# A change to a kernel

A Trainium2 kernel in raw Bass. Each change is traced through the code before it is run; then its result is given, and at the end why.

## The inputs

The reference program's inputs, by name, type and shape:

~~~text
r_dense_features: float32 [2048, 128]
ids: int32 [2048, 26]
tbl_0: float32 [1000, 128]
tbl_1: float32 [12500, 128]
tbl_2: float32 [12500, 128]
tbl_3: float32 [12500, 128]
tbl_4: float32 [12500, 128]
tbl_5: float32 [1000, 128]
tbl_6: float32 [1250, 128]
tbl_7: float32 [125000, 128]
tbl_8: float32 [1250, 128]
tbl_9: float32 [1000, 128]
tbl_10: float32 [1000, 128]
tbl_11: float32 [1000, 128]
tbl_12: float32 [12500, 128]
tbl_13: float32 [1000, 128]
tbl_14: float32 [1250, 128]
tbl_15: float32 [1250, 128]
tbl_16: float32 [1250, 128]
tbl_17: float32 [1000, 128]
tbl_18: float32 [1000, 128]
tbl_19: float32 [1000, 128]
tbl_20: float32 [12500, 128]
tbl_21: float32 [1250, 128]
tbl_22: float32 [1000, 128]
tbl_23: float32 [12500, 128]
tbl_24: float32 [1250, 128]
tbl_25: float32 [1000, 128]
W_top1: float32 [607, 512]
b_top1: float32 [512]
W_top2: float32 [512, 256]
b_top2: float32 [256]
W_top3: float32 [256, 1]
~~~

## The kernel

This version passes the check below. Lines that stand in the diff are not repeated here, as marked.

~~~python
from contextlib import ExitStack
import concourse.bass as bass
from concourse import mybir
F32 = mybir.dt.float32
F32R = mybir.dt.float32r
I32 = mybir.dt.int32
U32 = mybir.dt.uint32
ALU = mybir.AluOpType
ACT = mybir.ActivationFunctionType
P = 128
SUB = 128
UNIT = 2 * SUB
HOT = (0, 5, 9, 10, 11, 13, 17)
# ... lines 14 to 20 stand in the diff
ZP = NPAIR // ZCH
# ... lines 22 to 31 stand in the diff
    for a in range(NF):
        for b in range(a + 1, NF):
            at[a, b] = k
            k += 1
    return [at[min(ORDER[n], ORDER[m]), max(ORDER[n], ORDER[m])] for n in range(NF) for m in range(n + 1, NF)]
def pair_runs():
    runs, at = [], 0
    for n in range(NF - 1):
        m, left = n, NF - 1 - n
        while left:
            k = min(left, ZP - at % ZP)
            runs.append((n, m, at // ZP, at % ZP, k))
            at, m, left = at + k, m + k, left - k
    return runs
RUNS = pair_runs()
# ... lines 47 to 52 stand in the diff
    B, D = dense.shape
# ... lines 54 to 60 stand in the diff
    TP = tables[HOT[0]].shape[0] // NCH
    assert TP * NCH == tables[HOT[0]].shape[0] and D == P
    HC = NCH // 2
    PIECES = 2 * NHOT
    scratch = nc.dram_tensor("gram_scratch", [2, NF - 1, NF - 1, UNIT], F32, kind="Internal").ap()
    with ExitStack() as ctx:
        def sb(name, shape, dt=F32):
            return ctx.enter_context(nc.sbuf_tensor(name, shape, dt))
        def ps(name, shape, dt=F32):
            return ctx.enter_context(nc.psum_tensor(name, shape, dt))
        def sem(name):
            return ctx.enter_context(nc.semaphore(name))
# ... lines 73 to 95 stand in the diff
        ident_zero, ident_ready, rownum_ready = sem("ident_zero"), sem("ident_ready"), sem("rownum_ready")
        pad_ready = sem("pad_ready")
        w_loaded = sem("w_loaded")
        w1_merged = sem("w1_merged")
# ... lines 100 to 106 stand in the diff
        turned_ready, turned_taken = sem("turned_ready"), sem("turned_taken")
        onehot_ready, onehot_used = sem("onehot_ready"), sem("onehot_used")
        sum_ready, sum_taken = sem("sum_ready"), sem("sum_taken")
        quads_ready, quads_taken_v, quads_taken_s = sem("quads_ready"), sem("quads_taken_v"), sem("quads_taken_s")
        gram_stored = sem("gram_stored")
        z_loaded = [sem("z_loaded0"), sem("z_loaded1")]
        y_free = sem("y_free")
        def stage(t):
            per_buffer = SUB * SLOT // (NCH * D)
# ... lines 116 to 165 stand in the diff
                sp.dma_start(stage(t), tables[HOT[t]].rearrange("(p c) d -> p (c d)", c=NCH)).then_inc(staged[t], 16)
            sp.dma_start(w1[:, 0, :], W1[0:P, :]).then_inc(w_loaded, 16)
            sp.dma_start(w1_tail[:, :], W1[P + NPAIR:2 * P + NPAIR, :]).then_inc(w_loaded, 16)
            sp.dma_start(w1[0:ZP, 1:1 + ZCH, :], W1[P:P + NPAIR, :].rearrange("(c p) n -> p c n", p=ZP)
                         ).then_inc(w_loaded, 16)
            sp.dma_start(w2[:, :, :], W2.rearrange("(c p) n -> p c n", p=P)).then_inc(w_loaded, 16)
# ... lines 172 to 182 stand in the diff
            pool.wait_ge(ident_zero, 1)
            nc.gpsimd.affine_select(out=ident[:, :], in_=ident[:, :], compare_op=ALU.not_equal, fill=1.0, base=0,
# ... lines 185 to 301 stand in the diff
            nc.vector.memset(feats[:, 0:2, :, NF:SLOT], 0.0).then_inc(pad_ready, 1)
            for t in range(NHOT):
                dve.wait_ge(hi_ready, t + 1)
                nc.vector.tensor_tensor(hot_lo[0:TP, t, :, :].rearrange("p c d -> p (c d)"), stage(t),
                                        hot_hi[0:TP, t, :, :].rearrange("p c d -> p (c d)").bitcast(F32),
# ... lines 307 to 397 stand in the diff
    import concourse.bacc as bacc
    from concourse.bass_utils import run_bass_kernel_spmd as run
    nc = bacc.Bacc("TRN2", target_bir_lowering=False, num_devices=1)
    arrays = {}
    def given(name, a):
        a = np.ascontiguousarray(a)
        arrays[name] = a
        return nc.dram_tensor(name, a.shape, mybir.dt.from_np(a.dtype), kind="ExternalInput").ap()
    B = inputs["r_dense_features"].shape[0]
    dense = given("dense", inputs["r_dense_features"])
    ids = given("ids", inputs["ids"])
    ids_by_table = given("ids_by_table", np.asarray(inputs["ids"]).T[list(HOT)])
    tables = [given(f"table{t}", inputs[f"tbl_{t}"]) for t in range(NTAB)]
    W1 = np.asarray(inputs["W_top1"])
    order = list(range(P)) + pair_rows() + list(range(P + NPAIR, 2 * P + NPAIR))
    W1 = given("W1", W1[order])
    W2 = given("W2", inputs["W_top2"])
    b1, b2, W3 = (given(n, np.asarray(inputs[n]).reshape(-1, P).T) for n in ("b_top1", "b_top2", "W_top3"))
    out = nc.dram_tensor("out", [B, 1], F32, kind="ExternalOutput").ap()
    dlrm(nc, dense, ids, ids_by_table, tables, W1, b1, W2, b2, W3, out)
    return run(nc, [arrays], core_ids=[0]).results[0]["out"]
~~~

## The check

Each version is built for the chip and then run in the instruction-level simulator with its race detector on. The run must end, and the outputs must be finite and agree with the reference within bounds. A version can fail by a data race, a semaphore race, a deadlock, NaN or inf, wrong values, a read of memory that it has not written, or a refusal by the build. The simulator fills memory that was never written with NaN and refuses most reads of bytes that still belong to an earlier tile. The race detector takes semaphore waits and drains, with what follows from them, as order. Queue order serves between TensorE's matmuls and transposes, except in the row-tile case below; on another engine it does not order a compute instruction's write after an earlier compute instruction's read, whatever the distance. It also counts as data races, when nothing orders them, two engines on one PSUM bank and 32-partition quadrant, reads included; two matmuls from different row tiles of one tiling mode into one bank and quadrant; and two Pool instructions in which different Q7 cores both read or both write the same 16 partitions, the cores being counted from each operand's start partition. A wait on an engine's compute instruction covers its earlier compute instructions. Most reads of SBUF or PSUM bytes last written under another tensor's name are refused, padding included.

## Change 1, to the kernel above

~~~diff
--- before.py
+++ after.py
@@ -14,7 +14,7 @@
 NTAB = 26
 NF = NTAB + 1
 COLD = tuple(t for t in range(NTAB) if t not in HOT)
-ORDER = (0,) + tuple(1 + t for t in COLD) + tuple(1 + t for t in HOT)
+ORDER = tuple(1 + t for t in COLD) + (0,) + tuple(1 + t for t in HOT)
 NCOLD, NHOT = len(COLD), len(HOT)
 NPAIR = NF * (NF - 1) // 2
 ZCH = 3
@@ -22,10 +22,14 @@
 PB = 4
 BATCHES = [list(range(k, min(k + PB, NCOLD + 1))) for k in range(0, NCOLD + 1, PB)]
 NB = len(BATCHES)
+DENSE = NCOLD
+COLD_IN = [len([f for f in b if f != DENSE]) for b in BATCHES]
 SLOT = 32
 QUADS = SUB // 4
 GQ = 8
 GB = QUADS // GQ
+STEP = ("T0 G0 G1 L0 T1 G2 G3 T2 L1 L2 T3 G4 G5 T4 G6 G7 T5 L3 L4 T6 L5 D0 H0 T7 H1 H2 H3 "
+        "T8 L6 H4 H5 T9 H6").split()
 LOW = NF // 2
 def pair_rows():
     at, k = {}, P
@@ -47,6 +51,14 @@
 def reached(eng, semaphore, value):
     if not isinstance(value, int) or value > 0:
         eng.wait_ge(semaphore, value)
+def items(kinds):
+    return [(x[0], int(x[1:])) for x in STEP if x[0] in kinds]
+def sum_items(kinds):
+    n, out = 0, []
+    for kind, k in items(kinds):
+        out.append((kind, k, n))
+        n += kind in "LDH"
+    return out
 def settle(eng, passed):
     eng.sem_inc(passed, 1)
 def dlrm(nc, dense, ids, ids_by_table, tables, W1, b1, W2, b2, W3, out):
@@ -54,7 +66,9 @@
     H1, H2 = W2.shape
     O1, O2 = H1 // P, H2 // P
     NU = B // UNIT
-    GROUPS = O1 + O2 + 1
+    GROUPS = 1 + O1 + O2 + 1
+    assert items("T") == [("T", k) for k in range(2 * NB)] and items("G") == [("G", k) for k in range(2 * GB)]
+    assert items("L") == [("L", k) for k in range(NHOT)] and items("DH") == [("D", 0)] + [("H", k) for k in range(GROUPS - 1)]
     CH = {t: -(-tables[t].shape[0] // P) for t in HOT}
     assert len(set(CH.values())) == 1
     NCH = CH[HOT[0]]
@@ -73,23 +87,26 @@
         ident = sb("ident", [P, P])
         row_number = sb("row_number", [P, NCH])
         w1 = sb("w1", [P, 1 + ZCH, H1])
-        w1_tail = sb("w1_tail", [P, H1])
         w2 = sb("w2", [P, O1, H2])
         w3 = sb("w3", [P, O2])
         bias1 = sb("bias1", [P, O1])
         bias2 = sb("bias2", [P, O2])
         hot_hi = sb("hot_hi", [P, NHOT, NCH, D], F32R)
         hot_lo = sb("hot_lo", [P, NHOT, NCH, D], F32R)
-        ids_sb = sb("ids_sb", [P, 2, 2, NTAB], I32)
+        all_ids = sb("all_ids", [P, 2 * NU, NTAB], I32)
+        ids_now = sb("ids_now", [P, 2, NTAB], I32)
         rows = sb("rows", [P, 2, 1 + NCOLD, D])
         hot_ids = sb("hot_ids", [P, NHOT, UNIT], I32)
-        onehot = sb("onehot", [P, 2, HC, UNIT], F32R)
+        onehot = sb("onehot", [P, 2, 2, HC, UNIT], F32R)
         feats = sb("feats", [P, 4, SUB, SLOT])
         gram = sb("gram", [P, NF - 1, SUB])
         z = sb("z", [P, 2, ZCH, UNIT])
+        dense_rows = sb("dense_rows", [P, 2, D])
+        dense_t = sb("dense_t", [P, UNIT])
         h1 = sb("h1", [P, O1, UNIT])
         h2 = sb("h2", [P, O2, UNIT])
         y = sb("y", [1, UNIT])
+        w1_tail = h1[:, :, :].rearrange("p c n -> p (c n)")[:, 0:H1]
         turned = ps("turned", [P, 2, PB, P])
         sums = ps("sums", [P, 2, 2 * UNIT])
         quads = ps("quads", [P, 2, GQ, P])
@@ -100,7 +117,8 @@
         staged = [sem(f"staged{t}") for t in range(NHOT)]
         hi_ready, hot_ready = sem("hi_ready"), sem("hot_ready")
         sp_passed, pool_passed = sem("sp_passed"), sem("pool_passed")
-        ids_loaded = [sem("ids_loaded0"), sem("ids_loaded1")]
+        ids_loaded, ids_ready = sem("ids_loaded"), sem("ids_ready")
+        mlp_dense_loaded = sem("mlp_dense_loaded")
         dense_loaded = [sem(f"dense_loaded{a}") for a in range(2)]
         rows_loaded = [[sem(f"rows_loaded{a}_{k}") for k in range(NB)] for a in range(2)]
         hot_ids_loaded = sem("hot_ids_loaded")
@@ -116,50 +134,52 @@
             at = t % per_buffer * NCH * D
             return feats[0:TP, 2 + t // per_buffer, :, :].rearrange("p s f -> p (s f)")[:, at:at + NCH * D]
         def sums_before(u):
+            if isinstance(u, int) and u == 0:
+                return NHOT
             return 2 * NHOT + (NHOT + GROUPS) * (u - 1)
         def features(q, first, count):
             return feats[:, q, :, first:first + count].rearrange("p s f -> p f s")
         block = ctx.enter_context(nc.Block())
         @block.sync
         def _(sp):
-            def load_ids(u, par):
+            def load_hot_ids(u):
                 reached(sp, onehot_ready, PIECES * u)
                 settle(sp, sp_passed)
                 sp.dma_start(hot_ids[0:TP, :, :],
                              ids_by_table[0:NHOT, bass.ds(u * UNIT, UNIT)].unsqueeze(0).to_broadcast([TP, NHOT, UNIT])
                              ).then_inc(hot_ids_loaded, 16)
-                for k in range(NB):
-                    for a in range(2):
-                        reached(sp, rows_loaded[a][k], 16 * sum(f > 0 for f in BATCHES[k]) * (u - 1))
-                    settle(sp, sp_passed)
-                sp.dma_start(ids_sb[:, par, :, :],
-                             ids[bass.ds(u * UNIT, UNIT), :].rearrange("(a p) f -> p a f", p=P)
-                             ).then_inc(ids_loaded[par], 16)
             def load_dense(u, a):
-                reached(sp, turned_ready, 2 * NB * u - 2 * NB + a * NB + 1)
+                reached(sp, turned_ready, 2 * NB * u - 2 * NB + (a + 1) * NB)
                 settle(sp, sp_passed)
-                sp.dma_start(rows[:, a, 0, :], dense[bass.ds(u * UNIT + a * SUB, SUB), :]
+                sp.dma_start(rows[:, a, DENSE, :], dense[bass.ds(u * UNIT + a * SUB, SUB), :]
                              ).then_inc(dense_loaded[a], 16)
-            def step(u, par, j, more):
-                if more:
-                    load_ids(u + 1, 1 - par)
-                if not isinstance(u, int) or u > 0:
+            def load_mlp_dense(u):
+                sp.wait_ge(sum_ready, sums_before(u + 1))
+                settle(sp, sp_passed)
+                sp.dma_start(dense_rows[:, :, :], dense[bass.ds(u * UNIT, UNIT), :].rearrange("(a p) d -> p a d", p=P)
+                             ).then_inc(mlp_dense_loaded, 16)
+            def step(u, par, first=False, last=False):
+                if not first:
+                    load_mlp_dense(u - 1)
+                if not last:
+                    load_hot_ids(u + 1)
+                if not first:
                     sp.wait_ge(sum_ready, sums_before(u))
-                    settle(sp, sp_passed)
                 for a in range(2):
-                    if more:
-                        load_dense(u + 1, a)
-                    reached(sp, quads_taken_v, 2 * GB * u + (a + 1) * GB)
-                    reached(sp, quads_taken_s, 2 * GB * u + (a + 1) * GB)
+                    sp.wait_ge(quads_taken_v, 2 * GB * u + (a + 1) * GB)
+                    sp.wait_ge(quads_taken_s, 2 * GB * u + (a + 1) * GB)
                     settle(sp, sp_passed)
                     for n0, n1 in ((0, LOW), (LOW, NF - 1)):
                         sp.dma_start(scratch[par, n0:n1, n0:, a * SUB:(a + 1) * SUB], gram[n0:n1, n0:, :]
                                      ).then_inc(gram_stored, 16)
+                    if not last:
+                        load_dense(u + 1, a)
                 sp.wait_ge(gram_stored, 64 * u + 64)
                 settle(sp, sp_passed)
-                for n, m, c, p, k in RUNS:
+                for n, m, c, p, k in RUNS[::2] if last else RUNS:
                     sp.dma_start(z[p:p + k, par, c, :], scratch[par, n, m:m + k, :]).then_inc(z_loaded[par], 16)
-            load_ids(0, 0)
+            sp.dma_start(all_ids[:, :, :], ids.rearrange("(t p) f -> p t f", p=P)).then_inc(ids_loaded, 16)
+            load_hot_ids(0)
             load_dense(0, 0)
             load_dense(0, 1)
             for t in range(NHOT):
@@ -172,11 +192,11 @@
             sp.dma_start(w3[:, :], W3).then_inc(w_loaded, 16)
             sp.dma_start(bias1[:, :], b1).then_inc(w_loaded, 16)
             sp.dma_start(bias2[:, :], b2).then_inc(w_loaded, 16)
-            step(0, 0, 0, True)
+            step(0, 0, first=True)
             with sp.Fori(0, (NU - 2) // 2) as i:
-                step(2 * i + 1, 1, i, True)
-                step(2 * i + 2, 0, i + 1, True)
-            step(NU - 1, 1, NU // 2 - 1, False)
+                step(2 * i + 1, 1)
+                step(2 * i + 2, 0)
+            step(NU - 1, 1, last=True)
         @block.gpsimd
         def _(pool):
             nc.gpsimd.memset(ident[:, :], 0.0).then_inc(ident_zero, 1)
@@ -185,117 +205,130 @@
                                     pattern=[[-1, P]], channel_multiplier=1).then_inc(ident_ready, 1)
             nc.gpsimd.iota(row_number[:, :], pattern=[[1, NCH]], base=0, channel_multiplier=NCH,
                            allow_small_or_imprecise_dtypes=True).then_inc(rownum_ready, 1)
-            def step(u, par, j):
-                reached(pool, ids_loaded[par], 16 * j + 16)
-                settle(pool, pool_passed)
+            def step(u):
                 for a in range(2):
+                    for k in range(NB):
+                        reached(pool, rows_loaded[a][k], 16 * COLD_IN[k] * u)
+                    nc.gpsimd.tensor_copy(ids_now[:, a, :], all_ids[:, bass.ds(2 * u + a, 1), :].squeeze(1)
+                                          ).then_inc(ids_ready, 1)
+                    pool.wait_ge(ids_ready, 2 * u + a + 1)
+                    settle(pool, pool_passed)
                     for k, batch in enumerate(BATCHES):
                         reached(pool, turned_ready, 2 * NB * u - 2 * NB + a * NB + k + 1)
                         settle(pool, pool_passed)
                         for f in batch:
-                            if f == 0:
+                            if f == DENSE:
                                 continue
-                            t = COLD[f - 1]
+                            t = COLD[f]
                             nc.gpsimd.indirect_dma_start(
                                 out=rows[:, a, f, :], out_offset=None, in_=tables[t],
-                                in_offset=bass.IndirectOffsetOnAxis(ap=ids_sb[:, par, a, t:t + 1].bitcast(U32), axis=0),
+                                in_offset=bass.IndirectOffsetOnAxis(ap=ids_now[:, a, t:t + 1].bitcast(U32), axis=0),
                             ).then_inc(rows_loaded[a][k], 16)
-            step(0, 0, 0)
-            with pool.Fori(0, (NU - 2) // 2) as i:
+            pool.wait_ge(ids_loaded, 16)
+            step(0)
+            with pool.Fori(1, NU) as u:
+                step(u)
+        @block.tensor
+        def _(pe):
+            def transposes(u, k):
+                a, b = k // NB, k % NB
+                if DENSE in BATCHES[b]:
+                    pe.wait_ge(dense_loaded[a], 16 * u + 16)
+                pe.wait_ge(rows_loaded[a][b], 16 * COLD_IN[b] * (u + 1))
+                reached(pe, turned_taken, 2 * NB * u + k - 1)
+                for n, f in enumerate(BATCHES[b]):
+                    last = nc.tensor.transpose(turned[:, k % 2, n, :], rows[:, a, f, :], ident[:, :])
+                last.then_inc(turned_ready, 1)
+            def lookup(u, par, t, n, bank):
+                reached(pe, sum_taken, n - 1)
+                for c2 in range(2):
+                    pe.wait_ge(onehot_ready, PIECES * u + 2 * t + c2 + 1)
+                    for c in range(HC):
+                        chunk = c2 * HC + c
+                        pick = onehot[0:TP, (NHOT * par + t) % 2, c2, c, :]
+                        nc.tensor.matmul(sums[:, bank, 0:UNIT], hot_hi[0:TP, t, chunk, :], pick,
+                                         start=(chunk == 0), stop=False)
+                        last = nc.tensor.matmul(sums[:, bank, 0:UNIT], hot_lo[0:TP, t, chunk, :], pick,
+                                                start=False, stop=(chunk == NCH - 1))
+                    last.then_inc(sum_ready if c2 else onehot_used, 1)
+            def products(u, par, b):
+                q = 2 * par + b // GB
+                if b == 0:
+                    pe.wait_ge(sum_taken, sums_before(u))
+                    pe.wait_ge(turned_taken, 2 * NB * (u + 1))
+                reached(pe, quads_taken_v, 2 * GB * u + b - 1)
+                reached(pe, quads_taken_s, 2 * GB * u + b - 1)
+                for g in range(GQ):
+                    s = 4 * (b % GB * GQ + g)
+                    four = feats[:, q, s:s + 4, :]
+                    last = nc.tensor.matmul(quads[:, b % 2, g, 0:4 * (NF - 1)], four.rearrange("p s f -> p (s f)"),
+                                            four[:, :, 1:NF], start=True, stop=True)
+                last.then_inc(quads_ready, 1)
+            def dense_transposes(u, n, bank):
+                pe.wait_ge(mlp_dense_loaded, 16 * u + 16)
+                pe.wait_ge(sum_taken, n - 1)
+                for a in range(2):
+                    last = nc.tensor.transpose(sums[:, bank, a * SUB:(a + 1) * SUB], dense_rows[:, a, :], ident[:, :])
+                last.then_inc(sum_ready, 1)
+            def layer_sum(u, par, j, h, n, bank):
+                if h == 0:
+                    pe.wait_ge(z_loaded[par], 16 * len(RUNS) * (j + 1))
+                if h < O1:
+                    cols = slice(h * P, (h + 1) * P)
+                    terms = [(w1[0:ZP, 1 + c, cols], z[0:ZP, par, c, :]) for c in range(ZCH)]
+                    terms.append((w1[:, 0, cols], dense_t[:, :]))
+                elif h < O1 + O2:
+                    terms = [(w2[:, c, (h - O1) * P:(h - O1 + 1) * P], h1[:, c, :]) for c in range(O1)]
+                else:
+                    terms = [(w3[:, c:c + 1], h2[:, c, :]) for c in range(O2)]
+                pe.wait_ge(sum_taken, n if h in (0, O1, O1 + O2) else n - 1)
+                for k, (lhs, rhs) in enumerate(terms):
+                    last = nc.tensor.matmul(sums[0:lhs.shape[1], bank, 0:UNIT], lhs, rhs,
+                                            start=(k == 0), stop=(k == len(terms) - 1))
+                last.then_inc(sum_ready, 1)
+            def step(u, par, j, kinds="TLGDH"):
+                for kind, k, n in sum_items(kinds):
+                    bank = (sums_before(u if isinstance(u, int) else 2 + par) + n) % 2
+                    if kind == "T":
+                        transposes(u + 1, k)
+                    elif kind == "L":
+                        lookup(u + 1, 1 - par, k, sums_before(u) + n, bank)
+                    elif kind == "G":
+                        products(u, par, k)
+                    elif kind == "D":
+                        dense_transposes(u - 1, sums_before(u) + n, bank)
+                    else:
+                        layer_sum(u - 1, 1 - par, j - 1 + par, k, sums_before(u) + n, bank)
+            pe.wait_ge(rownum_ready, 1)
+            pe.wait_ge(ident_ready, 1)
+            for t in range(NHOT):
+                pe.wait_ge(hot_ready, t + 1)
+                lookup(0, 0, t, t, t % 2)
+            for k in range(2 * NB):
+                transposes(0, k)
+            pe.wait_ge(pad_ready, 2)
+            step(0, 0, 0, "TLG")
+            pe.wait_ge(w_loaded, 16 * 7)
+            pe.wait_ge(w1_merged, 1)
+            with pe.Fori(0, (NU - 2) // 2) as i:
                 step(2 * i + 1, 1, i)
                 step(2 * i + 2, 0, i + 1)
-            step(NU - 1, 1, NU // 2 - 1)
-        @block.tensor
-        def _(pe):
-            def transposes(u, par, a):
-                for k, batch in enumerate(BATCHES):
-                    if k == 0:
-                        pe.wait_ge(dense_loaded[a], 16 * u + 16)
-                    pe.wait_ge(rows_loaded[a][k], 16 * sum(f > 0 for f in batch) * (u + 1))
-                    reached(pe, turned_taken, 2 * NB * u + a * NB + k - 1)
-                    for n, f in enumerate(batch):
-                        last = nc.tensor.transpose(turned[:, (a * NB + k) % 2, n, :], rows[:, a, f, :], ident[:, :])
-                    last.then_inc(turned_ready, 1)
-            def lookups(u, n, bank):
-                for t in range(NHOT):
-                    reached(pe, sum_taken, n + t - 1)
-                    for c2 in range(2):
-                        pe.wait_ge(onehot_ready, PIECES * u + 2 * t + c2 + 1)
-                        for c in range(HC):
-                            chunk = c2 * HC + c
-                            nc.tensor.matmul(sums[:, (bank + t) % 2, 0:UNIT], hot_hi[0:TP, t, chunk, :],
-                                             onehot[0:TP, c2, c, :], start=(chunk == 0), stop=False)
-                            last = nc.tensor.matmul(sums[:, (bank + t) % 2, 0:UNIT], hot_lo[0:TP, t, chunk, :],
-                                                    onehot[0:TP, c2, c, :], start=False, stop=(chunk == NCH - 1))
-                        last.then_inc(sum_ready if c2 else onehot_used, 1)
-            def products(u, par, a):
-                q = 2 * par + a
-                pe.wait_ge(sum_taken, NHOT if isinstance(u, int) and u == 0 else sums_before(u))
-                pe.wait_ge(turned_taken, 2 * NB * u + (a + 1) * NB)
-                for b in range(GB):
-                    reached(pe, quads_taken_v, 2 * GB * u + a * GB + b - 1)
-                    reached(pe, quads_taken_s, 2 * GB * u + a * GB + b - 1)
-                    for g in range(GQ):
-                        four = feats[:, q, 4 * (b * GQ + g):4 * (b * GQ + g + 1), :]
-                        last = nc.tensor.matmul(quads[:, b % 2, g, 0:4 * (NF - 1)], four.rearrange("p s f -> p (s f)"),
-                                                four[:, :, 1:NF], start=True, stop=True)
-                    last.then_inc(quads_ready, 1)
-            def layers(u, par, j, n, bank):
-                def group(g, terms):
-                    pe.wait_ge(sum_taken, n + g - 1)
-                    for k, (lhs, rhs) in enumerate(terms):
-                        last = nc.tensor.matmul(sums[0:lhs.shape[1], (bank + g) % 2, 0:UNIT], lhs, rhs,
-                                                start=(k == 0), stop=(k == len(terms) - 1))
-                    last.then_inc(sum_ready, 1)
-                dense_t = feats[:, 2 * par:2 * par + 2, :, 0]
-                pe.wait_ge(z_loaded[par], 16 * len(RUNS) * (j + 1))
-                for o in range(O1):
-                    cols = slice(o * P, (o + 1) * P)
-                    group(o, [(w1[:, 0, cols], dense_t)]
-                          + [(w1[0:ZP, 1 + c, cols], z[0:ZP, par, c, :]) for c in range(ZCH)])
-                pe.wait_ge(sum_taken, n + O1)
-                for o in range(O2):
-                    group(O1 + o, [(w2[:, c, o * P:(o + 1) * P], h1[:, c, :]) for c in range(O1)])
-                pe.wait_ge(sum_taken, n + O1 + O2)
-                group(O1 + O2, [(w3[:, c:c + 1], h2[:, c, :]) for c in range(O2)])
-            pe.wait_ge(rownum_ready, 1)
-            pe.wait_ge(ident_ready, 1)
-            pe.wait_ge(hot_ready, NHOT)
-            lookups(0, 0, 0)
-            transposes(0, 0, 0)
-            lookups(1, NHOT, NHOT)
-            pe.wait_ge(pad_ready, 2)
-            products(0, 0, 0)
-            transposes(0, 0, 1)
-            products(0, 0, 1)
-            pe.wait_ge(w_loaded, 16 * 7)
-            pe.wait_ge(w1_merged, 1)
-            def step(u, par, j, more):
-                n, bank = sums_before(u), sums_before(par) % 2
-                transposes(u, par, 0)
-                if more:
-                    lookups(u + 1, n, bank)
-                    n, bank = n + NHOT, bank + NHOT
-                products(u, par, 0)
-                transposes(u, par, 1)
-                layers(u - 1, 1 - par, j - 1 + par, n, bank)
-                products(u, par, 1)
-            with pe.Fori(0, (NU - 2) // 2) as i:
-                step(2 * i + 1, 1, i, True)
-                step(2 * i + 2, 0, i + 1, True)
-            step(NU - 1, 1, NU // 2 - 1, False)
-            n = sums_before(NU - 1) + GROUPS
-            layers(NU - 1, 1, NU // 2 - 1, n, n)
-        def take_quads(eng, copy, taken, samples, u, a):
-            for b in range(GB):
-                eng.wait_ge(quads_ready, 2 * GB * u + a * GB + b + 1)
-                if b == 0:
-                    reached(eng, gram_stored, 64 * u + 32 * a)
-                for s in samples:
-                    block_s = quads[32 * s:32 * s + NF - 1, b % 2, :, s * (NF - 1):(s + 1) * (NF - 1)]
-                    at = 4 * b * GQ + s
-                    last = copy(gram[0:NF - 1, :, at:at + 4 * GQ - s:4], block_s.rearrange("p g m -> p m g"))
-                last.then_inc(taken, 1)
+            step(NU - 1, 1, NU // 2 - 1, "GDH")
+            for kind, k, n in sum_items("DH"):
+                n += sums_before(NU - 1) + GROUPS
+                if kind == "D":
+                    dense_transposes(NU - 1, n, n % 2)
+                else:
+                    layer_sum(NU - 1, 1, NU // 2 - 1, k, n, n % 2)
+        def take_quads(eng, copy, taken, samples, u, b):
+            eng.wait_ge(quads_ready, 2 * GB * u + b + 1)
+            if b % GB == 0:
+                reached(eng, gram_stored, 64 * u + 32 * (b // GB))
+            for s in samples:
+                block_s = quads[32 * s:32 * s + NF - 1, b % 2, :, s * (NF - 1):(s + 1) * (NF - 1)]
+                at = 4 * (b % GB) * GQ + s
+                last = copy(gram[0:NF - 1, :, at:at + 4 * GQ - s:4], block_s.rearrange("p g m -> p m g"))
+            last.then_inc(taken, 1)
         @block.vector
         def _(dve):
             nc.vector.memset(y[0:1, :], 0.0).then_inc(y_free, 16)
@@ -307,91 +340,113 @@
                                         ALU.subtract).then_inc(hot_ready, 1)
             dve.wait_ge(hot_ready, NHOT)
             nc.vector.memset(feats[:, 2:4, :, NF:SLOT], 0.0).then_inc(pad_ready, 1)
-            def make_onehots(u, n):
-                dve.wait_ge(hot_ids_loaded, 16 * u + 16)
-                for t in range(NHOT):
-                    for c2 in range(2):
-                        if c2 == 0:
-                            reached(dve, onehot_used, NHOT * u + t)
-                        else:
-                            reached(dve, sum_ready, n + t)
-                        for c in range(HC):
-                            chunk = c2 * HC + c
-                            last = nc.vector.tensor_scalar(onehot[0:TP, c2, c, :], hot_ids[0:TP, t, :],
-                                                           row_number[0:TP, chunk:chunk + 1], None, ALU.is_equal)
-                        last.then_inc(onehot_ready, 1)
-            def step(u, more):
-                if more:
-                    make_onehots(u + 1, NHOT if isinstance(u, int) and u == 0 else sums_before(u))
-                for a in range(2):
-                    take_quads(dve, nc.vector.tensor_copy, quads_taken_v, (0, 1), u, a)
+            def make_onehot(u, par, t):
+                if t == 0:
+                    dve.wait_ge(hot_ids_loaded, 16 * u + 16)
+                for c2 in range(2):
+                    reached(dve, onehot_used, NHOT * u + t - 1 + c2)
+                    for c in range(HC):
+                        chunk = c2 * HC + c
+                        last = nc.vector.tensor_scalar(onehot[0:TP, (NHOT * par + t) % 2, c2, c, :],
+                                                       hot_ids[0:TP, t, :], row_number[0:TP, chunk:chunk + 1], None,
+                                                       ALU.is_equal)
+                    last.then_inc(onehot_ready, 1)
+            def ahead():
+                order = []
+                for kind, k in items("LG"):
+                    at = len(order)
+                    if kind == "L":
+                        gs = [n for n, x in enumerate(order) if x[0] == "G"]
+                        at = gs[-1] if gs else 0
+                        while at < len(order) and order[at][0] == "L":
+                            at += 1
+                        ls = [n for n, x in enumerate(order) if x[0] == "L"]
+                        at = max(at, ls[-1] + 1 if ls else 0)
+                    order.insert(at, (kind, k))
+                return order
+            def step(u, par, kinds="LG"):
+                for kind, k in ahead():
+                    if kind == "L" and kind in kinds:
+                        make_onehot(u + 1, 1 - par, k)
+                    elif kind == "G":
+                        take_quads(dve, nc.vector.tensor_copy, quads_taken_v, (0, 1), u, k)
             dve.wait_ge(rownum_ready, 1)
-            make_onehots(0, 0)
-            step(0, True)
+            for t in range(NHOT):
+                make_onehot(0, 0, t)
             dve.wait_ge(w_loaded, 16 * 7)
-            nc.vector.tensor_tensor(w1[:, 0, :], w1[:, 0, :], w1_tail[:, :], ALU.add).then_inc(w1_merged, 1)
+            nc.vector.tensor_tensor(w1[:, 0, :], w1[:, 0, :], w1_tail, ALU.add).then_inc(w1_merged, 1)
+            step(0, 0)
             with dve.Fori(0, (NU - 2) // 2) as i:
-                step(2 * i + 1, True)
-                step(2 * i + 2, True)
-            step(NU - 1, False)
+                step(2 * i + 1, 1)
+                step(2 * i + 2, 0)
+            step(NU - 1, 1, "G")
         @block.scalar
         def _(act):
-            def take_turned(u, par, a):
-                for k, batch in enumerate(BATCHES):
-                    act.wait_ge(turned_ready, 2 * NB * u + a * NB + k + 1)
-                    nc.scalar.activation(features(2 * par + a, batch[0], len(batch)),
-                                         turned[:, (a * NB + k) % 2, 0:len(batch), :], ACT.Copy
-                                         ).then_inc(turned_taken, 1)
-            def take_lookups(u, par, n, bank):
-                for t in range(NHOT):
-                    act.wait_ge(sum_ready, n + t + 1)
-                    nc.scalar.activation(feats[:, 2 * par:2 * par + 2, :, 1 + NCOLD + t],
-                                         sums[:, (bank + t) % 2, 0:UNIT].rearrange("p (a s) -> p a s", a=2), ACT.Copy
-                                         ).then_inc(sum_taken, 1)
-            def take_layers(u, n, bank):
-                def group(g, out_ap, m, func, **more):
-                    act.wait_ge(sum_ready, n + g + 1)
-                    nc.scalar.activation(out_ap, sums[0:m, (bank + g) % 2, 0:UNIT], func, **more
-                                         ).then_inc(sum_taken, 1)
-                for o in range(O1):
-                    group(o, h1[:, o, :], P, ACT.Relu, bias=bias1[:, o:o + 1])
-                for o in range(O2):
-                    group(O1 + o, h2[:, o, :], P, ACT.Relu, bias=bias2[:, o:o + 1])
-                act.wait_ge(y_free, 16 * u + 16)
-                group(O1 + O2, y[0:1, :], 1, ACT.Copy)
-                act.wait_ge(sum_taken, n + GROUPS)
-                act.dma_start(out[bass.ds(u * UNIT, UNIT), :].rearrange("n o -> o n"), y[0:1, :]
-                              ).then_inc(y_free, 16)
-            def take_products(u, a):
-                take_quads(act, lambda o, i: nc.scalar.activation(o, i, ACT.Copy), quads_taken_s, (2, 3), u, a)
+            def take_turned(u, par, k):
+                a, batch = k // NB, BATCHES[k % NB]
+                act.wait_ge(turned_ready, 2 * NB * u + k + 1)
+                nc.scalar.activation(features(2 * par + a, batch[0], len(batch)), turned[:, k % 2, 0:len(batch), :],
+                                     ACT.Copy).then_inc(turned_taken, 1)
+            def take_lookup(par, t, n, bank):
+                act.wait_ge(sum_ready, n + 1)
+                nc.scalar.activation(feats[:, 2 * par:2 * par + 2, :, 1 + NCOLD + t],
+                                     sums[:, bank, 0:UNIT].rearrange("p (a s) -> p a s", a=2), ACT.Copy
+                                     ).then_inc(sum_taken, 1)
+            def take_dense(n, bank):
+                act.wait_ge(sum_ready, n + 1)
+                nc.scalar.activation(dense_t[:, :], sums[:, bank, 0:UNIT], ACT.Copy).then_inc(sum_taken, 1)
+            def take_layer(u, h, n, bank):
+                act.wait_ge(sum_ready, n + 1)
+                if h < O1:
+                    o, bias = h1[:, h, :], bias1[:, h:h + 1]
+                elif h < O1 + O2:
+                    o, bias = h2[:, h - O1, :], bias2[:, h - O1:h - O1 + 1]
+                else:
+                    act.wait_ge(y_free, 16 * u + 16)
+                    nc.scalar.activation(y[0:1, :], sums[0:1, bank, 0:UNIT], ACT.Copy).then_inc(sum_taken, 1)
+                    act.wait_ge(sum_taken, n + 1)
+                    act.dma_start(out[bass.ds(u * UNIT, UNIT), :].rearrange("n o -> o n"), y[0:1, :]
+                                  ).then_inc(y_free, 16)
+                    return
+                nc.scalar.activation(o, sums[:, bank, 0:UNIT], ACT.Relu, bias=bias).then_inc(sum_taken, 1)
+            def step(u, par, kinds="TLGDH"):
+                for kind, k, n in sum_items(kinds):
+                    bank = (sums_before(u if isinstance(u, int) else 2 + par) + n) % 2
+                    if kind == "T":
+                        take_turned(u + 1, 1 - par, k)
+                    elif kind == "L":
+                        take_lookup(1 - par, k, sums_before(u) + n, bank)
+                    elif kind == "G":
+                        take_quads(act, lambda o, i: nc.scalar.activation(o, i, ACT.Copy), quads_taken_s, (2, 3), u, k)
+                    elif kind == "D":
+                        take_dense(sums_before(u) + n, bank)
+                    else:
+                        take_layer(u - 1, k, sums_before(u) + n, bank)
             for t in range(NHOT):
                 act.wait_ge(staged[t], 16)
                 nc.scalar.activation(hot_hi[0:TP, t, :, :].rearrange("p c d -> p (c d)"), stage(t), ACT.Copy
                                      ).then_inc(hi_ready, 1)
-            take_lookups(0, 0, 0, 0)
-            take_turned(0, 0, 0)
+            for t in range(NHOT):
+                take_lookup(0, t, t, t % 2)
+            for k in range(2 * NB):
+                take_turned(0, 0, k)
             act.wait_ge(hot_ready, NHOT)
-            take_lookups(1, 1, NHOT, NHOT)
-            take_products(0, 0)
-            take_turned(0, 0, 1)
-            take_products(0, 1)
+            step(0, 0, "TLG")
             act.wait_ge(w_loaded, 16 * 7)
-            def step(u, par, more):
-                n, bank = sums_before(u), sums_before(par) % 2
-                take_turned(u, par, 0)
-                if more:
-                    take_lookups(u + 1, 1 - par, n, bank)
-                    n, bank = n + NHOT, bank + NHOT
-                take_products(u, 0)
-                take_turned(u, par, 1)
-                take_layers(u - 1, n, bank)
-                take_products(u, 1)
+            act.wait_ge(w1_merged, 1)
             with act.Fori(0, (NU - 2) // 2) as i:
-                step(2 * i + 1, 1, True)
-                step(2 * i + 2, 0, True)
-            step(NU - 1, 1, False)
-            n = sums_before(NU - 1) + GROUPS
-            take_layers(NU - 1, n, n)
+                step(2 * i + 1, 1)
+                step(2 * i + 2, 0)
+            step(NU - 1, 1, "GDH")
+            act.wait_ge(gram_stored, 64 * NU)
+            for n, m, c, p, k in RUNS[1::2]:
+                act.dma_start(z[p:p + k, 1, c, :], scratch[1, n, m:m + k, :]).then_inc(z_loaded[1], 16)
+            for kind, k, n in sum_items("DH"):
+                n += sums_before(NU - 1) + GROUPS
+                if kind == "D":
+                    take_dense(n, n % 2)
+                else:
+                    take_layer(NU - 1, k, n, n % 2)
             act.wait_ge(y_free, 16 * NU + 16)
 def kernel(**inputs):
     import numpy as np
~~~

### Trace

1. The hunks, in order.
- `ORDER` moves dense feature 0 from the first position to after the cold ones.
- New constants `DENSE`, `COLD_IN` and the `STEP` schedule, with helpers `items` and `sum_items`. `GROUPS` grows by one.
- Buffers: `w1_tail` becomes a view of `h1`; `ids_sb` becomes `all_ids` plus `ids_now`; `onehot` gets two slots; `dense_rows` and `dense_t` are new.
- Semaphores: `ids_loaded` becomes single; `ids_ready` and `mlp_dense_loaded` are new.
- SP: `load_hot_ids`, `load_dense`, the new `load_mlp_dense`, a new `step`; the last unit's z loads are split with ACT.
- Pool: ids are copied per half unit; one Fori from 1 to NU.
- PE, DVE and ACT follow `STEP`; a new "D" item transposes `dense_rows` into `sums` and copies it to `dense_t`.

2. Constants. NCOLD = 19 and NHOT = 7. The 20 entries make 5 batches of 4, so NB = 5 and `DENSE` = 19 lies in the last batch; `COLD_IN` = 4, 4, 4, 4, 3. QUADS = 32 and GB = 4. `STEP` holds T0 to T9, G0 to G7, L0 to L6, D0 and H0 to H6. The assert needs GROUPS - 1 = 7, so O1 + O2 = 6 and GROUPS = 8. Columns 0 to 18 are cold, 19 is dense and 20 to 26 are hot. That agrees with `ORDER` and with `1 + NCOLD + t`.

3. Sum counts. Prologue lookups are sums 0 to 6, and `sums_before(0)` = 7. Step 0 adds seven, so step 1 starts at 14, which is `2 * NHOT`. Each later step adds 15. Bank parity in the loop uses `2 + par`: for par 1, `sums_before(3)` = 44, even like `sums_before(1)` = 14. For par 0, `sums_before(2)` = 29, odd, like 59 for u = 4. The wait `sum_taken, n - 1` releases the bank of sum n - 2. Closed.

4. Does `w1_tail` in `h1` collide? It is a view of the same tensor, so the name does not change. DVE reads it after `w_loaded` reaches 112. ACT writes `h1` first in step 1, after `act.wait_ge(w1_merged, 1)`. Closed.

5. Pool ids. Before the copy for (u, a), `reached(pool, rows_loaded[a][k], 16 * COLD_IN[k] * u)` covers every gather of unit u - 1 that read `ids_now[:, a, :]`. `ids_ready` at 2u + a + 1 orders the copy before the gathers. Row blocks 2u + a of `all_ids` match u * 256 + a * 128. The gather's write to `rows` waits for `turned_ready` of the previous unit's batch k. Closed.

6. Dense row for the Gram path. `load_dense(u, a)` waits for `turned_ready` at 10u - 10 + 5(a + 1), which is the batch holding slot 19. PE waits `dense_loaded[a]` at 16u + 16 in that batch. Closed by `if DENSE in BATCHES[b]`.

7. `onehot` slots. The table index g = 7u + t has slot parity `(NHOT * par + t) % 2`. For c2 = 0 the wait is `onehot_used` at g - 1, so lookup g - 2 has used its first half. For c2 = 1 it is g: lookup g - 1's first half is done, which on PE follows all of g - 2. No race.

8. Does the DVE order close a cycle? `ahead()` gives G0 L0 G1 G2 L1 L2 G3, and so on, with L3 to L6 before G7. Making L2's second half needs PE's L1 first half, which follows products G3; those need only G0 and G1 taken. L6's second half needs L5's first half; before that PE needs G7's products, which need G5 taken, and DVE has already taken G6. T9 needs `dense_loaded[1]`, loaded after G7 is taken, which needs L5 on PE, and L5 is ahead of T9. No cycle there.

9. `feats`, `gram` and z reuse. ACT writes unit u + 1's features after PE's transposes in step u, and these follow unit u - 1's products on PE; the check lets a wait on a compute instruction cover earlier compute instructions of the engine. `take_quads` waits `gram_stored` at 64u and 64u + 32. SP's z loads for unit u wait `sum_ready` at `sums_before(u)`, after unit u - 2's layers. Quads readers use quadrants 0, 1 on DVE and 2, 3 on ACT, so the bank-by-quadrant rule of the Trainium skill's PSUM page is met.

10. `dense_rows`, middle trips. SP step u begins with `load_mlp_dense(u - 1)`, waiting `sum_ready` at `sums_before(u)`; the D of step u - 1, which read unit u - 2, is over by then. PE step u runs `dense_transposes(u - 1, ...)`, waiting `mlp_dense_loaded` at 16(u - 1) + 16 = 16u. By SP step u exactly u loads have been issued, for units 0 to u - 1. For u = 1 the wait is 16 with one load; the counts meet. `dense_t` is read at H0 after `sum_taken` reaches n, D included.

11. `dense_rows`, first and last trips. `step(0, 0, first=True)` skips the load. The Fori covers steps 1 to NU - 2, loading units 0 to NU - 3. `step(NU - 1, 1, last=True)` calls `load_mlp_dense(u - 1)`, loading unit NU - 2. Right after it comes `@block.gpsimd`, so SP has nothing further. The total is NU - 1 loads, and `mlp_dense_loaded` ends at 16(NU - 1).

12. What does the PE tail want? After `step(NU - 1, 1, NU // 2 - 1, "GDH")`, which covers unit NU - 2, the loop over `sum_items("DH")` calls `dense_transposes(NU - 1, n, n % 2)`. Its first line is `pe.wait_ge(mlp_dense_loaded, 16 * u + 16)`, which is 16 * NU, one load more than is ever issued.

13. Could another line supply it? The only `.then_inc(mlp_dense_loaded, 16)` is in `load_mlp_dense`, and its only call is under `if not first:` with u - 1. ACT's tail waits `gram_stored, 64 * NU` and loads only z runs, raising `z_loaded[1]`. All of SP's waits and loads, and ACT's whole body, are printed. So PE stops at the final D0. ACT stops in `take_dense` on `sum_ready`, and the last unit's output is never stored.

14. Remaining places. In the split z loads, SP issues `RUNS[::2]` and ACT `RUNS[1::2]`, together all of `RUNS`, after the gram stores, so that count is whole. The SBUF total is not formed here. The new transposes put fp32 into one bank of `sums`, 256 columns, which is legal.

15. Weighing. No race or wrong index came out of steps 2 to 10. The missing load of unit NU - 1's MLP dense rows is certain on every schedule and for any NU. The forecast is that all earlier units complete and PE then waits for ever on `mlp_dense_loaded`, a hang at the tail.

Verdict before the run: it deadlocks (chance of passing: 3 in 100).

### Result

The version deadlocked.

~~~text
DeadlockException: Deadlock detected!
simulate(): machine quiescent with 12 timeline(s) still parked — deadlock:
  The program has branches, so an instruction said to be still to come may never run.
  Core 0: PE is stuck at I-2153 (EventSemaphore, just before kernel.py:271): mlp_dense_loaded (Sem119) is 112 and must be >= 128. Everything found on this core that adds to it has run; SP I-325 (DMACopy, kernel.py:159) is the last in program order.
  Core 0: DVE is stuck at I-3239 (EventSemaphore, just after kernel.py:330): barrier_Pool_Activation_PE_DVE_SP_release (Sem97) is 0 and must be >= 1. PL I-3244 (EventSemaphore) would add 4, but comes 1 instruction after I-3243, where PL is stuck.
  Core 0: ACT is stuck at I-3210 (Activation, k
~~~

## Trying a fix

Steps 10 to 13 found it. PE's stop at `mlp_dense_loaded`, 112 against 128, is the tail's `16 * u + 16` with NU = 8: seven loads issued, eight wanted. The repair here adds the eighth load, but not behind `sums_before(NU)`, because step NU - 1 makes no lookup sums.

~~~diff
--- before.py
+++ after.py
@@ -154,6 +154,6 @@
                 sp.dma_start(rows[:, a, DENSE, :], dense[bass.ds(u * UNIT + a * SUB, SUB), :]
                              ).then_inc(dense_loaded[a], 16)
-            def load_mlp_dense(u):
-                sp.wait_ge(sum_ready, sums_before(u + 1))
+            def load_mlp_dense(u, sums_done):
+                sp.wait_ge(sum_ready, sums_done)
                 settle(sp, sp_passed)
                 sp.dma_start(dense_rows[:, :, :], dense[bass.ds(u * UNIT, UNIT), :].rearrange("(a p) d -> p a d", p=P)
@@ -161,5 +161,5 @@
             def step(u, par, first=False, last=False):
                 if not first:
-                    load_mlp_dense(u - 1)
+                    load_mlp_dense(u - 1, sums_before(u))
                 if not last:
                     load_hot_ids(u + 1)
@@ -198,4 +198,5 @@
                 step(2 * i + 2, 0)
             step(NU - 1, 1, last=True)
+            load_mlp_dense(NU - 1, sums_before(NU - 1) + 1)
         @block.gpsimd
         def _(pool):
~~~

The eighth load brings the count to 128. Its wait, 104 + 1 = 105 on `sum_ready`, is met by D0 of step NU - 1, the last reader of the old `dense_rows`; that D0 also waited for 112 first, so data and semaphore are ordered. Waiting for `sums_before(8)` = 119 would hang, since only 112 sums precede the tail. No buffer grows. The remaining risk is a race or wrong value in the tail, which never ran to its end. Chance of passing: 90 in 100.

The patched version passed the check.

The run confirms that the eighth load, behind its wait for 105 sums, lets the tail finish with outputs in bounds and no race reported; the patched version was not run on a chip. The patch cures the fault and keeps the whole change. SP issues that load after the last unit's gram stores and its share of the z loads, though its own wait asks only for the D sum.

## Why change 1 failed

The deciding rule comes from the code: a semaphore wait needs every increment it counts to be issued, and none of them may stand behind a wait that needs the waiter itself to go on. Before the change no count of MLP dense loads existed. `dense_t` was the view `feats[:, 2 * par:2 * par + 2, :, 0]`, filled by the Gram path's own transposes, so the last unit's layers needed no dense load of their own. A chip would hang too (not run); the Trainium skill's page on debugging hangs lists unsatisfiable semaphore waits as a cause.

The trace in hindsight. The forecast was right, and by the real cause. Steps 11 to 13 decided it, and they hold: SP's loads end one short of what PE's tail waits for. Step 13's search for another incrementer agrees with the message, which names an SP DMA copy as the last to add. Step 3 overstates: "Each later step adds 15" is true of the loop's steps, but the last step, run with "GDH", adds 8. That changes nothing that step 3 closed, yet it decides which count the repair's wait may use. The patched version's pass shows that the checker met no race or cycle in the places that steps 3 to 10 closed, under its own rules. Step 14 left the SBUF total open, and the simulation having run shows that the build accepted it.

To carry over. When a load is moved so that each step serves the previous unit, count its issues against the consumer's waits through the tail, and check that the wait in front of an added last load covers the last read of the buffer and needs no increment that can come only after the consumer has passed its wait for that load.
